# A change to a kernel

A Trainium2 kernel in Tile. Each change is traced through the code before it is run; then its result is given, and at the end why.

## The kernel

This version passes the check below.

~~~python
from collections import deque
from contextlib import ExitStack
import concourse.bass as bass
import concourse.tile as tile
from concourse import mybir
from concourse.masks import make_identity
from concourse._compat import with_exitstack
F32 = mybir.dt.float32
AF = mybir.ActivationFunctionType
ALU = mybir.AluOpType
AX = mybir.AxisListType
P = 128
GB = 4
NEG_INF = -1e30
LN_EPS = 1e-5
@with_exitstack
def tile_cross_attention_block(
    ctx: ExitStack,
    tc: tile.TileContext,
    x: bass.AP,
    c: bass.AP,
    Wq: bass.AP,
    Wk: bass.AP,
    Wv: bass.AP,
    Wo: bass.AP,
    W1: bass.AP,
    W2: bass.AP,
    bq: bass.AP,
    bk: bass.AP,
    b1: bass.AP,
    bv: bass.AP,
    bo: bass.AP,
    b2: bass.AP,
    ln1_g: bass.AP,
    ln1_b: bass.AP,
    ln2_g: bass.AP,
    ln2_b: bass.AP,
    out: bass.AP,
):
    nc = tc.nc
    B, S, D = x.shape
    assert S == P
    DFF = W1.shape[1]
    H = 16
    DK = D // H
    KC = D // P
    FC = DFF // P
    NG = B // GB
    GT = GB * P
    NS = P // 32
    HH = H // 2
    QSCALE = 1.0 / DK ** 0.5
    ctx.enter_context(tc.manual_schedule(engines={mybir.EngineType.PE}))
    const = ctx.enter_context(tc.tile_pool(name="const", bufs=1))
    loads = ctx.enter_context(tc.tile_pool(name="loads", bufs=2))
    proj = ctx.enter_context(tc.tile_pool(name="proj", bufs=2))
    soft = ctx.enter_context(tc.tile_pool(name="soft", bufs=2))
    ffn = ctx.enter_context(tc.tile_pool(name="ffn", bufs=2))
    small = ctx.enter_context(tc.tile_pool(name="small", bufs=4))
    ps_2 = ctx.enter_context(tc.tile_pool(name="ps_2", bufs=2, space=bass.MemoryType.PSUM))
    ps_1 = ctx.enter_context(tc.tile_pool(name="ps_1", bufs=4, space=bass.MemoryType.PSUM))
    def load(g):
        xg = loads.tile([P, GB, D], F32, tag="xg", name=f"xg_{g}")
        cg = loads.tile([P, GB, D], F32, tag="cg", name=f"cg_{g}")
        nc.sync.dma_start(xg, x[g * GB : (g + 1) * GB].rearrange("b p d -> p b d"))
        nc.sync.dma_start(cg, c[g * GB : (g + 1) * GB].rearrange("b p d -> p b d"))
        return xg, cg
    loaded = {0: load(0)}
    def weight(w, name):
        n = w.shape[0] // P
        t = const.tile([P, n, w.shape[1]], F32, tag=name, name=name)
        nc.scalar.dma_start(t, w.rearrange("(k p) n -> p k n", p=P))
        return t
    def column(v, name):
        t = const.tile([P, v.shape[1]], F32, tag=name, name=name)
        nc.scalar.dma_start(t, v)
        return t
    def row(v, name):
        t = const.tile([P, v.shape[1]], F32, tag=name, name=name)
        nc.scalar.dma_start(t, v.to_broadcast([P, v.shape[1]]))
        return t
    ident = const.tile([P, P], F32, tag="ident", name="ident")
    make_identity(nc, ident)
    wq = weight(Wq, "wq")
    wk = weight(Wk, "wk")
    wv = weight(Wv, "wv")
    bq_c = column(bq, "bq_c")
    bk_c = column(bk, "bk_c")
    bv_r = row(bv, "bv_r")
    wo = weight(Wo, "wo")
    bo_r = row(bo, "bo_r")
    g1_r = row(ln1_g, "g1_r")
    be1_r = row(ln1_b, "be1_r")
    w1 = weight(W1, "w1")
    b1_c = column(b1, "b1_c")
    w2 = weight(W2, "w2")
    b2_r = row(b2, "b2_r")
    g2_r = row(ln2_g, "g2_r")
    be2_r = row(ln2_b, "be2_r")
    eps = const.tile([P, 1], F32, tag="eps", name="eps")
    nc.gpsimd.memset(eps, LN_EPS)
    neg = const.tile([P, P], F32, tag="neg", name="neg")
    nc.gpsimd.memset(neg, 0.0)
    nc.gpsimd.affine_select(
        out=neg, in_=neg, compare_op=ALU.is_gt, fill=NEG_INF, base=0,
        pattern=[[-1, P]], channel_multiplier=1,
    )
    live = const.tile([P, 1], F32, tag="live", name="live")
    nc.gpsimd.memset(live, 1.0)
    nc.gpsimd.affine_select(
        out=live, in_=live, compare_op=ALU.is_gt, fill=0.0, base=0,
        pattern=[[0, 1]], channel_multiplier=1,
    )
    half4 = const.tile([P, 2, NS], F32, tag="half4", name="half4")
    half = const.tile([P, 2], F32, tag="half", name="half")
    nc.gpsimd.memset(half4, 1.0)
    for e in range(2):
        nc.gpsimd.affine_select(
            out=half4[:, e, :], in_=half4[:, e, :], compare_op=ALU.is_ge, fill=0.0,
            base=-DK * e, pattern=[[-32, NS]], channel_multiplier=1,
        )
        nc.gpsimd.affine_select(
            out=half4[:, e, :], in_=half4[:, e, :], compare_op=ALU.is_ge, fill=0.0,
            base=DK * e + DK - 1, pattern=[[32, NS]], channel_multiplier=-1,
        )
    nc.vector.tensor_reduce(half, half4, AX.X, ALU.add)
    bkh = const.tile([P, KC, 2], F32, tag="bkh", name="bkh")
    for m in range(KC):
        nc.vector.tensor_scalar(bkh[:, m, :], half, bk_c[:, m : m + 1], None, ALU.mult)
    bqs_c = const.tile([P, KC], F32, tag="bqs_c", name="bqs_c")
    nc.vector.tensor_scalar(bqs_c, bq_c, QSCALE, None, ALU.mult)
    be1b_r = const.tile([P, D], F32, tag="be1b_r", name="be1b_r")
    nc.gpsimd.tensor_tensor(be1b_r, be1_r, b2_r, ALU.add)
    vzs = []
    for i in range(2):
        vz = const.tile([P, GB, HH, 4, DK], F32, tag=f"vz{i}", name=f"vz{i}")
        nc.gpsimd.memset(vz, 0.0)
        vzs.append(vz)
    def bank(name):
        return ps_1.tile([P, 512], F32, tag="ps1", name=name)
    def pair(name):
        return ps_2.tile([P, 2, 512], F32, tag="ps2", name=name)
    states = {}
    dense = deque()
    def add(us, fn, *args):
        dense.append((us, fn, args))
    done_us = [0.0]
    def run_dense(us):
        done_us[0] -= us
        while dense and done_us[0] < 0:
            cost, fn, args = dense.popleft()
            fn(*args)
            done_us[0] += cost
        if not dense:
            done_us[0] = 0.0
    def transposed(src, dst, k, name):
        pt = bank(f"{name}_{k}")
        for b in range(GB):
            nc.tensor.transpose(
                pt[:, b * P : (b + 1) * P], src[:, b, k * P : (k + 1) * P], ident
            )
        nc.scalar.copy(dst[:, k, :], pt)
    def start_group(g):
        st = states[g] = {}
        xg, cg = loaded.pop(g)
        st["xg"], st["cg"] = xg, cg
        st["xT"] = proj.tile([P, KC, GT], F32, tag="xT", name=f"xT_{g}", bufs=1)
        st["cT"] = proj.tile([P, KC, GT], F32, tag="cT", name=f"cT_{g}", bufs=1)
        st["qT"] = proj.tile([P, KC, GT], F32, tag="qT", name=f"qT_{g}")
        st["kT"] = proj.tile([P, KC, 2, GT], F32, tag="kT", name=f"kT_{g}")
        st["vz"] = vzs[g % 2]
        st["xb"] = proj.tile([P, GB, D], F32, tag="xb", name=f"xb_{g}")
        nc.gpsimd.tensor_tensor(
            st["xb"], xg, bo_r[:, None, :].to_broadcast([P, GB, D]), ALU.add
        )
        st["t1"] = ffn.tile([P, GB, D], F32, tag="t1", name=f"t1_{g}")
    def do_transpose(g, which, k):
        st = states[g]
        transposed(st[which + "g"], st[which + "T"], k, f"pt{which}_{g}")
    def do_q(g, m):
        st = states[g]
        pq = bank(f"pq_{g}_{m}")
        for k in range(KC):
            nc.tensor.matmul(
                pq, wq[:, k, m * P : (m + 1) * P], st["xT"][:, k, :],
                start=(k == 0), stop=(k == KC - 1),
            )
        nc.scalar.activation(
            st["qT"][:, m, :], pq, AF.Identity, bias=bqs_c[:, m : m + 1], scale=QSCALE
        )
    def do_k(g, m):
        st = states[g]
        pk = bank(f"pk_{g}_{m}")
        for k in range(KC):
            nc.tensor.matmul(
                pk, wk[:, k, m * P : (m + 1) * P], st["cT"][:, k, :],
                start=(k == 0), stop=(k == KC - 1),
            )
        nc.scalar.activation(
            st["kT"][:, m, 0, :], pk, AF.Identity, bias=bkh[:, m, 0:1], scale=half[:, 0:1]
        )
        nc.vector.tensor_scalar(
            st["kT"][:, m, 1, :], pk, bk_c[:, m : m + 1], half[:, 1:2], ALU.add, ALU.mult
        )
    def do_v(g, b):
        st = states[g]
        pv = bank(f"pv_{g}_{b}")
        for k in range(KC):
            nc.tensor.matmul(
                pv[:, :D], st["cT"][:, k, b * P : (b + 1) * P], wv[:, k, :],
                start=(k == 0), stop=(k == KC - 1),
            )
        nc.vector.tensor_tensor(
            st["vz"][:, b, :, 0:4:3, :],
            pv[:, :D].rearrange("p (r e d) -> p r e d", e=2, d=DK),
            bv_r.rearrange("p (r e d) -> p r e d", e=2, d=DK),
            ALU.add,
        )
    def queue_projections(g):
        add(0.0, start_group, g)
        for k in range(KC):
            add(0.44, do_transpose, g, "x", k)
        for k in range(KC):
            add(0.44, do_transpose, g, "c", k)
        for m in range(KC):
            add(1.72, do_q, g, m)
            add(1.72, do_k, g, m)
        for b in range(GB):
            add(0.86, do_v, g, b)
    def scores(g, b):
        st = states[g]
        cols = slice(b * P, (b + 1) * P)
        sps = [pair(f"pss_{g}_{b}_{t}") for t in range(2)]
        for m in range(KC):
            for r in range(NS):
                strip = slice(32 * r, 32 * r + 32)
                nc.tensor.matmul(
                    sps[r // 2][:, r % 2, m * 256 : (m + 1) * 256].rearrange(
                        "p (e j) -> p e j", e=2
                    ),
                    st["qT"][strip, m, cols],
                    st["kT"][strip, m, :, cols],
                    start=True, stop=True,
                )
        sm = soft.tile([P, H, P], F32, tag="sm", name=f"sm_{g}_{b}")
        nmx = small.tile([P, H], F32, tag="nmx", name=f"nmx_{g}_{b}")
        for t in range(2):
            part = slice(t * HH, (t + 1) * HH)
            nc.vector.tensor_tensor(
                sm[:, part, :],
                sps[t].rearrange("p r (n j) -> p (r n) j", j=P),
                neg[:, None, :].to_broadcast([P, HH, P]),
                ALU.add,
            )
            nc.vector.tensor_reduce(
                nmx[:, part], sm[:, part, :], AX.X, ALU.max, negate=True
            )
            if t == 0:
                nc.gpsimd.tensor_tensor(
                    sm[:, part, :], sm[:, part, :],
                    nmx[:, part, None].to_broadcast([P, HH, P]), ALU.add,
                )
        part = slice(0, HH)
        nc.scalar.activation(sm[:, part, :], sm[:, part, :], AF.Exp)
        for n in range(HH, H):
            nc.scalar.activation(
                sm[:, n, :], sm[:, n, :], AF.Exp, bias=nmx[:, n : n + 1], scale=1.0
            )
        sums = small.tile([P, H], F32, tag="sums", name=f"sums_{g}_{b}")
        for t in range(2):
            part = slice(t * HH, (t + 1) * HH)
            nc.vector.tensor_reduce(sums[:, part], sm[:, part, :], AX.X, ALU.add)
        rs = small.tile([P, KC, NS, 2], F32, tag="rs", name=f"rs_{g}_{b}")
        nc.vector.reciprocal(
            rs.rearrange("p m r e -> p r m e"),
            sums.rearrange("p (r m e) -> p r m e", m=KC, e=2),
        )
        rb = soft.tile([P, H, DK], F32, tag="rb", name=f"rb_{g}_{b}")
        nc.gpsimd.tensor_scalar(
            rb,
            rs.rearrange("p m r e -> p (m r e)")[:, :, None].to_broadcast([P, H, DK]),
            live, 1.0, ALU.mult, ALU.mult,
        )
        st["sm", b], st["rb", b] = sm, rb
    def turn(g, b):
        st = states[g]
        sm = st.pop(("sm", b))
        pT = soft.tile([P, H, P], F32, tag="pT", name=f"pT_{g}_{b}")
        for t in range(2):
            pt = pair(f"ptp_{g}_{b}_{t}")
            for i in range(HH):
                nc.tensor.transpose(
                    pt[:, i // 4, (i % 4) * P : (i % 4 + 1) * P], sm[:, HH * t + i, :], ident
                )
            src = pt.rearrange("p r j -> p (r j)")
            dst = pT[:, HH * t : HH * (t + 1), :].rearrange("p h i -> p (h i)")
            nc.scalar.copy(dst, src)
        st["pT", b] = pT
    def weigh(g, b):
        st = states[g]
        pT, rb = st.pop(("pT", b)), st.pop(("rb", b))
        pr = bank(f"pr_{g}_{b}")
        for m in range(KC):
            nc.tensor.transpose(
                pr[:, m * P : (m + 1) * P],
                rb[:, m * HH : (m + 1) * HH, :].rearrange("p h d -> p (h d)"),
                ident,
            )
        rT = soft.tile([P, KC * P], F32, tag="rT", name=f"rT_{g}_{b}")
        nc.scalar.copy(rT, pr[:, : KC * P])
        pc = bank(f"pc_{g}_{b}")
        for m in range(KC):
            for e in range(2):
                for j in range(NS):
                    nc.tensor.matmul(
                        pc[32 * j : 32 * j + 32, m * P : (m + 1) * P],
                        st["vz"][:, b, 4 * m + j, 2 * e : 2 * e + 2, :].rearrange(
                            "p e d -> p (e d)"
                        ),
                        pT[:, 4 * j + 2 * m + e, :],
                        start=(e == 0), stop=(e == 1),
                    )
        cxT = soft.tile([P, KC * P], F32, tag="cxT", name=f"cxT_{g}_{b}")
        nc.vector.tensor_tensor(cxT, pc[:, : KC * P], rT, ALU.mult)
        st["cxT", b] = cxT
    def attention_out(g, b):
        st = states[g]
        cxT = st.pop(("cxT", b))
        po = bank(f"po_{g}_{b}")
        for k in range(KC):
            nc.tensor.matmul(
                po[:, :D], cxT[:, k * P : (k + 1) * P], wo[:, k, :],
                start=(k == 0), stop=(k == KC - 1),
            )
        t1 = st["t1"][:, b, :]
        nc.vector.tensor_tensor(t1, po[:, :D], st["xb"][:, b, :], ALU.add)
        stats(t1, mv_of(g)[:, 1, b, :], f"st1_{g}_{b}")
    mvs = {}
    def mv_of(g):
        if g not in mvs:
            mvs[g] = small.tile([P, 2, GB, 2], F32, tag="mv", name=f"mv_{g}")
        return mvs[g]
    def stats(t, mv, name):
        bs = small.tile([P, 6], F32, tag="bs", name=name)
        nc.vector.bn_stats(bs, t)
        nc.vector.bn_aggr(mv, bs)
    def norms(g):
        mv = mvs.pop(g)
        lo, hi = (0 if g > 0 else 1), (2 if g < NG else 1)
        sd = small.tile([P, 2, GB, 1], F32, tag="sd", name=f"sd_{g}")
        nb = small.tile([P, 2, GB, 1], F32, tag="nb", name=f"nb_{g}")
        sl = slice(lo, hi)
        nc.scalar.activation(
            sd[:, sl], mv[:, sl, :, 1:2], AF.Sqrt, bias=eps, scale=1.0
        )
        nc.vector.reciprocal(sd[:, sl], sd[:, sl])
        nc.vector.scalar_tensor_tensor(
            nb[:, sl], mv[:, sl, :, 0:1], -1.0, sd[:, sl], ALU.mult, ALU.mult
        )
        if g < NG:
            st = states[g]
            z = st["t1"]
            x1 = ffn.tile([P, GB, D], F32, tag="x1", name=f"x1_{g}", bufs=1)
            x1b = ffn.tile([P, GB, D], F32, tag="x1b", name=f"x1b_{g}")
            for b in range(GB):
                nc.scalar.activation(
                    z[:, b, :], z[:, b, :], AF.Identity,
                    bias=nb[:, 1, b, :], scale=sd[:, 1, b, :],
                )
                nc.gpsimd.tensor_tensor(z[:, b, :], z[:, b, :], g1_r, ALU.mult)
                nc.gpsimd.tensor_tensor(x1[:, b, :], z[:, b, :], be1_r, ALU.add)
            nc.gpsimd.tensor_tensor(
                x1b, z, be1b_r[:, None, :].to_broadcast([P, GB, D]), ALU.add
            )
            st["x1"], st["x1b"] = x1, x1b
            st["x1T"] = ffn.tile([P, KC, GT], F32, tag="x1T", name=f"x1T_{g}")
            st["hT"] = ffn.tile([P, FC, GT], F32, tag="hT", name=f"hT_{g}", bufs=1)
        if g > 0:
            t2 = states[g - 1]["t2"]
            for b in range(GB):
                nc.scalar.activation(
                    t2[:, b, :], t2[:, b, :], AF.Identity,
                    bias=nb[:, 0, b, :], scale=sd[:, 0, b, :],
                )
            nc.gpsimd.tensor_tensor(
                t2, t2, g2_r[:, None, :].to_broadcast([P, GB, D]), ALU.mult
            )
            nc.gpsimd.tensor_tensor(
                t2, t2, be2_r[:, None, :].to_broadcast([P, GB, D]), ALU.add
            )
            nc.gpsimd.dma_start(
                out[(g - 1) * GB : g * GB].rearrange("b p d -> p b d"), t2
            )
            del states[g - 1]
    def do_x1T(g, k):
        st = states[g]
        transposed(st["x1"], st["x1T"], k, f"ptn_{g}")
    def hidden(g, f):
        st = states[g]
        ph = bank(f"ph_{g}_{f}")
        for k in range(KC):
            nc.tensor.matmul(
                ph, w1[:, k, f * P : (f + 1) * P], st["x1T"][:, k, :],
                start=(k == 0), stop=(k == KC - 1),
            )
        nc.scalar.activation(
            st["hT"][:, f, :], ph, AF.Relu, bias=b1_c[:, f : f + 1], scale=1.0
        )
    def second(g, b):
        st = states[g]
        if b == 0:
            st["t2"] = ffn.tile([P, GB, D], F32, tag="t2", name=f"t2_{g}")
        py = bank(f"py_{g}_{b}")
        for f in range(FC):
            nc.tensor.matmul(
                py[:, :D], st["hT"][:, f, b * P : (b + 1) * P], w2[:, f, :],
                start=(f == 0), stop=(f == FC - 1),
            )
        t2 = st["t2"][:, b, :]
        nc.vector.tensor_tensor(t2, py[:, :D], st["x1b"][:, b, :], ALU.add)
        stats(t2, mv_of(g + 1)[:, 0, b, :], f"st2_{g}_{b}")
    def queue_feed_forward(g):
        for k in range(KC):
            add(0.44, do_x1T, g, k)
        for f in range(FC):
            add(1.72, hidden, g, f)
        for b in range(GB):
            add(3.45, second, g, b)
    if NG > 1:
        loaded[1] = load(1)
    queue_projections(0)
    run_dense(1e9)
    done_us[0] = 0.0
    NSEQ = B
    for s in range(NSEQ + 1):
        g, b = divmod(s, GB)
        pg, pb = divmod(s - 1, GB)
        if b == 0 and g + 1 < NG:
            queue_projections(g + 1)
        if b == 1 and g > 0:
            queue_feed_forward(g - 1)
        if s > 0:
            turn(pg, pb)
        run_dense(1.7)
        if s < NSEQ:
            scores(g, b)
        run_dense(1.7)
        if s > 0:
            weigh(pg, pb)
        run_dense(2.6)
        if s > 0:
            attention_out(pg, pb)
            if pb == GB - 1:
                norms(pg)
        if b == 1 and g + 2 < NG:
            loaded[g + 2] = load(g + 2)
        run_dense(4.3)
    run_dense(1e9)
    queue_feed_forward(NG - 1)
    run_dense(1e9)
    norms(NG)
_PLAIN = ["x", "ctx_1024", "L0_xattn_Wq", "L0_xattn_Wk", "L0_xattn_Wv", "L0_xattn_Wo", "L0_xattn_W1", "L0_xattn_W2"]
_COLUMNS = ["L0_xattn_bq", "L0_xattn_bk", "L0_xattn_b1"]
_ROWS = ["L0_xattn_bv", "L0_xattn_bo", "L0_xattn_b2", "L0_xattn_ln1_g", "L0_xattn_ln1_b", "L0_xattn_ln2_g", "L0_xattn_ln2_b"]
_OUTS = [((128, 128, 256), "float32")]
def kernel(**inputs):
    import numpy as _np
    import concourse.bacc as _bacc
    import concourse.tile as _tile
    from concourse import mybir as _mybir
    from concourse.bass_utils import run_bass_kernel_spmd as _run
    nc = _bacc.Bacc("TRN2", target_bir_lowering=False, num_devices=1)
    arrays, args = {}, []
    for name in _PLAIN + _COLUMNS + _ROWS:
        a = _np.asarray(inputs[name])
        if name in _COLUMNS:
            a = a.reshape(-1, P).T
        elif name in _ROWS:
            a = a.reshape(1, -1)
        a = _np.ascontiguousarray(a)
        arrays[f"in_{name}_dram"] = a
        args.append(nc.dram_tensor(f"in_{name}_dram", a.shape, _mybir.dt.from_np(a.dtype), kind="ExternalInput").ap())
    for i, (shape, dtype) in enumerate(_OUTS):
        dt = _mybir.dt.from_np(_np.dtype(dtype))
        args.append(nc.dram_tensor(f"out_{i}_dram", shape, dt, kind="ExternalOutput").ap())
    with _tile.TileContext(nc) as tc:
        tile_cross_attention_block(tc, *args)
    r = _run(nc, [arrays], core_ids=[0])
    got = tuple(r.results[0][f"out_{i}_dram"] for i in range(len(_OUTS)))
    return got[0]
~~~

## The check

Each version is built for the chip and then run in the instruction-level simulator with its race detector on. The run must end, and the outputs must be finite and agree with the reference within bounds. A version can fail by a data race, a semaphore race, a deadlock, NaN or inf, wrong values, a read of memory that it has not written, or a refusal by the build. The simulator fills memory that was never written with NaN and refuses most reads of bytes that still belong to an earlier tile. Tile gives a tile its slot at its first write; tiles of one tag take their slots in the order in which the code first writes them, while other ready work may be reordered; a deadlock over slots is found when the kernel is built.

## Change 1, to the kernel above

~~~diff
--- before.py
+++ after.py
@@ -50,7 +50,10 @@
     NS = P // 32
     HH = H // 2
     QSCALE = 1.0 / DK ** 0.5
-    ctx.enter_context(tc.manual_schedule(engines={mybir.EngineType.PE}))
+    ET = mybir.EngineType
+    ctx.enter_context(
+        tc.manual_schedule(engines={ET.PE, ET.DVE, ET.Activation, ET.Pool})
+    )
     const = ctx.enter_context(tc.tile_pool(name="const", bufs=1))
     loads = ctx.enter_context(tc.tile_pool(name="loads", bufs=2))
     proj = ctx.enter_context(tc.tile_pool(name="proj", bufs=2))
@@ -142,41 +145,50 @@
         return ps_2.tile([P, 2, 512], F32, tag="ps2", name=name)
     states = {}
     dense = deque()
+    later = deque()
     def add(us, fn, *args):
         dense.append((us, fn, args))
-    done_us = [0.0]
-    def run_dense(us):
-        done_us[0] -= us
-        while dense and done_us[0] < 0:
-            cost, fn, args = dense.popleft()
-            fn(*args)
-            done_us[0] += cost
-        if not dense:
-            done_us[0] = 0.0
-    def transposed(src, dst, k, name):
+    def taker(queue):
+        owed = [0.0]
+        def take(us):
+            owed[0] += us
+            while queue and owed[0] > 0:
+                cost, fn, args = queue.popleft()
+                fn(*args)
+                owed[0] -= cost
+            if not queue:
+                owed[0] = min(owed[0], 0.0)
+        return take
+    run_dense, run_later = taker(dense), taker(later)
+    def transposed(src, dst, k, name, on_act=True):
         pt = bank(f"{name}_{k}")
         for b in range(GB):
             nc.tensor.transpose(
                 pt[:, b * P : (b + 1) * P], src[:, b, k * P : (k + 1) * P], ident
             )
-        nc.scalar.copy(dst[:, k, :], pt)
+        if on_act:
+            nc.scalar.copy(dst[:, k, :], pt)
+        else:
+            nc.vector.tensor_copy(dst[:, k, :], pt)
+    def add_bo(g):
+        st = states[g]
+        st["xb"] = proj.tile([P, GB, D], F32, tag="xb", name=f"xb_{g}")
+        nc.gpsimd.tensor_tensor(
+            st["xb"], st["xg"], bo_r[:, None, :].to_broadcast([P, GB, D]), ALU.add
+        )
     def start_group(g):
         st = states[g] = {}
-        xg, cg = loaded.pop(g)
-        st["xg"], st["cg"] = xg, cg
+        st["xg"], st["cg"] = loaded.pop(g)
         st["xT"] = proj.tile([P, KC, GT], F32, tag="xT", name=f"xT_{g}", bufs=1)
         st["cT"] = proj.tile([P, KC, GT], F32, tag="cT", name=f"cT_{g}", bufs=1)
         st["qT"] = proj.tile([P, KC, GT], F32, tag="qT", name=f"qT_{g}")
         st["kT"] = proj.tile([P, KC, 2, GT], F32, tag="kT", name=f"kT_{g}")
         st["vz"] = vzs[g % 2]
-        st["xb"] = proj.tile([P, GB, D], F32, tag="xb", name=f"xb_{g}")
-        nc.gpsimd.tensor_tensor(
-            st["xb"], xg, bo_r[:, None, :].to_broadcast([P, GB, D]), ALU.add
-        )
-        st["t1"] = ffn.tile([P, GB, D], F32, tag="t1", name=f"t1_{g}")
     def do_transpose(g, which, k):
-        st = states[g]
-        transposed(st[which + "g"], st[which + "T"], k, f"pt{which}_{g}")
+        if g not in states:
+            start_group(g)
+        st = states[g]
+        transposed(st[which + "g"], st[which + "T"], k, f"pt{which}_{g}", which == "x")
     def do_q(g, m):
         st = states[g]
         pq = bank(f"pq_{g}_{m}")
@@ -216,12 +228,8 @@
             bv_r.rearrange("p (r e d) -> p r e d", e=2, d=DK),
             ALU.add,
         )
+    TURNS = [(which, k) for which in "xc" for k in range(KC)]
     def queue_projections(g):
-        add(0.0, start_group, g)
-        for k in range(KC):
-            add(0.44, do_transpose, g, "x", k)
-        for k in range(KC):
-            add(0.44, do_transpose, g, "c", k)
         for m in range(KC):
             add(1.72, do_q, g, m)
             add(1.72, do_k, g, m)
@@ -242,38 +250,42 @@
                     st["kT"][strip, m, :, cols],
                     start=True, stop=True,
                 )
-        sm = soft.tile([P, H, P], F32, tag="sm", name=f"sm_{g}_{b}")
-        nmx = small.tile([P, H], F32, tag="nmx", name=f"nmx_{g}_{b}")
+        st["sps", b] = sps
+        st["sm", b] = soft.tile([P, H, P], F32, tag="sm", name=f"sm_{g}_{b}")
+        st["nmx", b] = small.tile([P, H], F32, tag="nmx", name=f"nmx_{g}_{b}")
+    def mask(g, b, t):
+        st = states[g]
+        part = slice(t * HH, (t + 1) * HH)
+        nc.vector.tensor_tensor(
+            st["sm", b][:, part, :],
+            st["sps", b][t].rearrange("p r (n j) -> p (r n) j", j=P),
+            neg[:, None, :].to_broadcast([P, HH, P]),
+            ALU.add,
+        )
+    def maximum(g, b, t):
+        st = states[g]
+        part = slice(t * HH, (t + 1) * HH)
+        sm, nmx = st["sm", b], st["nmx", b]
+        nc.vector.tensor_reduce(nmx[:, part], sm[:, part, :], AX.X, ALU.max, negate=True)
+        nc.gpsimd.tensor_tensor(
+            sm[:, part, :], sm[:, part, :],
+            nmx[:, part, None].to_broadcast([P, HH, P]), ALU.add,
+        )
+    def exponential(g, b, t):
+        sm = states[g]["sm", b]
+        part = slice(t * HH, (t + 1) * HH)
+        nc.scalar.activation(sm[:, part, :], sm[:, part, :], AF.Exp)
+    def sums(g, b):
+        st = states[g]
+        sm = st["sm", b]
+        su = small.tile([P, H], F32, tag="su", name=f"su_{g}_{b}")
         for t in range(2):
             part = slice(t * HH, (t + 1) * HH)
-            nc.vector.tensor_tensor(
-                sm[:, part, :],
-                sps[t].rearrange("p r (n j) -> p (r n) j", j=P),
-                neg[:, None, :].to_broadcast([P, HH, P]),
-                ALU.add,
-            )
-            nc.vector.tensor_reduce(
-                nmx[:, part], sm[:, part, :], AX.X, ALU.max, negate=True
-            )
-            if t == 0:
-                nc.gpsimd.tensor_tensor(
-                    sm[:, part, :], sm[:, part, :],
-                    nmx[:, part, None].to_broadcast([P, HH, P]), ALU.add,
-                )
-        part = slice(0, HH)
-        nc.scalar.activation(sm[:, part, :], sm[:, part, :], AF.Exp)
-        for n in range(HH, H):
-            nc.scalar.activation(
-                sm[:, n, :], sm[:, n, :], AF.Exp, bias=nmx[:, n : n + 1], scale=1.0
-            )
-        sums = small.tile([P, H], F32, tag="sums", name=f"sums_{g}_{b}")
-        for t in range(2):
-            part = slice(t * HH, (t + 1) * HH)
-            nc.vector.tensor_reduce(sums[:, part], sm[:, part, :], AX.X, ALU.add)
+            nc.vector.tensor_reduce(su[:, part], sm[:, part, :], AX.X, ALU.add)
         rs = small.tile([P, KC, NS, 2], F32, tag="rs", name=f"rs_{g}_{b}")
         nc.vector.reciprocal(
             rs.rearrange("p m r e -> p r m e"),
-            sums.rearrange("p (r m e) -> p r m e", m=KC, e=2),
+            su.rearrange("p (r m e) -> p r m e", m=KC, e=2),
         )
         rb = soft.tile([P, H, DK], F32, tag="rb", name=f"rb_{g}_{b}")
         nc.gpsimd.tensor_scalar(
@@ -281,10 +293,10 @@
             rs.rearrange("p m r e -> p (m r e)")[:, :, None].to_broadcast([P, H, DK]),
             live, 1.0, ALU.mult, ALU.mult,
         )
-        st["sm", b], st["rb", b] = sm, rb
+        st["rb", b] = rb
     def turn(g, b):
         st = states[g]
-        sm = st.pop(("sm", b))
+        sm = st["sm", b]
         pT = soft.tile([P, H, P], F32, tag="pT", name=f"pT_{g}_{b}")
         for t in range(2):
             pt = pair(f"ptp_{g}_{b}_{t}")
@@ -292,9 +304,10 @@
                 nc.tensor.transpose(
                     pt[:, i // 4, (i % 4) * P : (i % 4 + 1) * P], sm[:, HH * t + i, :], ident
                 )
-            src = pt.rearrange("p r j -> p (r j)")
-            dst = pT[:, HH * t : HH * (t + 1), :].rearrange("p h i -> p (h i)")
-            nc.scalar.copy(dst, src)
+            nc.scalar.copy(
+                pT[:, HH * t : HH * (t + 1), :].rearrange("p h i -> p (h i)"),
+                pt.rearrange("p r j -> p (r j)"),
+            )
         st["pT", b] = pT
     def weigh(g, b):
         st = states[g]
@@ -320,8 +333,13 @@
                         pT[:, 4 * j + 2 * m + e, :],
                         start=(e == 0), stop=(e == 1),
                     )
+        st["pc", b], st["rT", b] = pc, rT
+    def context(g, b):
+        st = states[g]
         cxT = soft.tile([P, KC * P], F32, tag="cxT", name=f"cxT_{g}_{b}")
-        nc.vector.tensor_tensor(cxT, pc[:, : KC * P], rT, ALU.mult)
+        nc.vector.tensor_tensor(
+            cxT, st.pop(("pc", b))[:, : KC * P], st.pop(("rT", b)), ALU.mult
+        )
         st["cxT", b] = cxT
     def attention_out(g, b):
         st = states[g]
@@ -332,8 +350,13 @@
                 po[:, :D], cxT[:, k * P : (k + 1) * P], wo[:, k, :],
                 start=(k == 0), stop=(k == KC - 1),
             )
+        st["po", b] = po
+    def attention_sum(g, b):
+        st = states[g]
+        if b == 0:
+            st["t1"] = ffn.tile([P, GB, D], F32, tag="t1", name=f"t1_{g}")
         t1 = st["t1"][:, b, :]
-        nc.vector.tensor_tensor(t1, po[:, :D], st["xb"][:, b, :], ALU.add)
+        nc.vector.tensor_tensor(t1, st.pop(("po", b))[:, :D], st["xb"][:, b, :], ALU.add)
         stats(t1, mv_of(g)[:, 1, b, :], f"st1_{g}_{b}")
     mvs = {}
     def mv_of(g):
@@ -344,12 +367,33 @@
         bs = small.tile([P, 6], F32, tag="bs", name=name)
         nc.vector.bn_stats(bs, t)
         nc.vector.bn_aggr(mv, bs)
+    def gain1(g, b):
+        st = states[g]
+        z = st["t1"]
+        nc.gpsimd.tensor_tensor(z[:, b, :], z[:, b, :], g1_r, ALU.mult)
+        nc.gpsimd.tensor_tensor(st["x1"][:, b, :], z[:, b, :], be1_r, ALU.add)
+    def residual1(g):
+        st = states[g]
+        nc.gpsimd.tensor_tensor(
+            st["x1b"], st["t1"], be1b_r[:, None, :].to_broadcast([P, GB, D]), ALU.add
+        )
+    def gain2(g):
+        t2 = states[g]["t2"]
+        nc.gpsimd.tensor_tensor(
+            t2, t2, g2_r[:, None, :].to_broadcast([P, GB, D]), ALU.mult
+        )
+    def store(g):
+        t2 = states[g]["t2"]
+        nc.gpsimd.tensor_tensor(
+            t2, t2, be2_r[:, None, :].to_broadcast([P, GB, D]), ALU.add
+        )
+        nc.gpsimd.dma_start(out[g * GB : (g + 1) * GB].rearrange("b p d -> p b d"), t2)
+        del states[g]
     def norms(g):
         mv = mvs.pop(g)
-        lo, hi = (0 if g > 0 else 1), (2 if g < NG else 1)
+        sl = slice(0 if g > 0 else 1, 2 if g < NG else 1)
         sd = small.tile([P, 2, GB, 1], F32, tag="sd", name=f"sd_{g}")
         nb = small.tile([P, 2, GB, 1], F32, tag="nb", name=f"nb_{g}")
-        sl = slice(lo, hi)
         nc.scalar.activation(
             sd[:, sl], mv[:, sl, :, 1:2], AF.Sqrt, bias=eps, scale=1.0
         )
@@ -359,22 +403,17 @@
         )
         if g < NG:
             st = states[g]
-            z = st["t1"]
-            x1 = ffn.tile([P, GB, D], F32, tag="x1", name=f"x1_{g}", bufs=1)
-            x1b = ffn.tile([P, GB, D], F32, tag="x1b", name=f"x1b_{g}")
+            st["x1"] = ffn.tile([P, GB, D], F32, tag="x1", name=f"x1_{g}", bufs=1)
+            st["x1b"] = ffn.tile([P, GB, D], F32, tag="x1b", name=f"x1b_{g}")
+            st["x1T"] = ffn.tile([P, KC, GT], F32, tag="x1T", name=f"x1T_{g}")
+            st["hT"] = ffn.tile([P, FC, GT], F32, tag="hT", name=f"hT_{g}", bufs=1)
             for b in range(GB):
                 nc.scalar.activation(
-                    z[:, b, :], z[:, b, :], AF.Identity,
+                    st["t1"][:, b, :], st["t1"][:, b, :], AF.Identity,
                     bias=nb[:, 1, b, :], scale=sd[:, 1, b, :],
                 )
-                nc.gpsimd.tensor_tensor(z[:, b, :], z[:, b, :], g1_r, ALU.mult)
-                nc.gpsimd.tensor_tensor(x1[:, b, :], z[:, b, :], be1_r, ALU.add)
-            nc.gpsimd.tensor_tensor(
-                x1b, z, be1b_r[:, None, :].to_broadcast([P, GB, D]), ALU.add
-            )
-            st["x1"], st["x1b"] = x1, x1b
-            st["x1T"] = ffn.tile([P, KC, GT], F32, tag="x1T", name=f"x1T_{g}")
-            st["hT"] = ffn.tile([P, FC, GT], F32, tag="hT", name=f"hT_{g}", bufs=1)
+                gain1(g, b)
+            later.append((2.4, residual1, (g,)))
         if g > 0:
             t2 = states[g - 1]["t2"]
             for b in range(GB):
@@ -382,16 +421,8 @@
                     t2[:, b, :], t2[:, b, :], AF.Identity,
                     bias=nb[:, 0, b, :], scale=sd[:, 0, b, :],
                 )
-            nc.gpsimd.tensor_tensor(
-                t2, t2, g2_r[:, None, :].to_broadcast([P, GB, D]), ALU.mult
-            )
-            nc.gpsimd.tensor_tensor(
-                t2, t2, be2_r[:, None, :].to_broadcast([P, GB, D]), ALU.add
-            )
-            nc.gpsimd.dma_start(
-                out[(g - 1) * GB : g * GB].rearrange("b p d -> p b d"), t2
-            )
-            del states[g - 1]
+            later.append((2.4, gain2, (g - 1,)))
+            later.append((2.4, store, (g - 1,)))
     def do_x1T(g, k):
         st = states[g]
         transposed(st["x1"], st["x1T"], k, f"ptn_{g}")
@@ -406,59 +437,96 @@
         nc.scalar.activation(
             st["hT"][:, f, :], ph, AF.Relu, bias=b1_c[:, f : f + 1], scale=1.0
         )
-    def second(g, b):
-        st = states[g]
-        if b == 0:
+    def second(g, b, part):
+        st = states[g]
+        if b == 0 and part == 0:
             st["t2"] = ffn.tile([P, GB, D], F32, tag="t2", name=f"t2_{g}")
-        py = bank(f"py_{g}_{b}")
-        for f in range(FC):
+        if part == 0:
+            st["py"] = bank(f"py_{g}_{b}")
+        py = st["py"]
+        for f in range(part * FC // 2, (part + 1) * FC // 2):
             nc.tensor.matmul(
                 py[:, :D], st["hT"][:, f, b * P : (b + 1) * P], w2[:, f, :],
                 start=(f == 0), stop=(f == FC - 1),
             )
-        t2 = st["t2"][:, b, :]
-        nc.vector.tensor_tensor(t2, py[:, :D], st["x1b"][:, b, :], ALU.add)
-        stats(t2, mv_of(g + 1)[:, 0, b, :], f"st2_{g}_{b}")
-    def queue_feed_forward(g):
+        if part == 1:
+            t2 = st["t2"][:, b, :]
+            nc.vector.tensor_tensor(t2, py[:, :D], st["x1b"][:, b, :], ALU.add)
+            stats(t2, mv_of(g + 1)[:, 0, b, :], f"st2_{g}_{b}")
+    def queue_feed_forward(g, turned):
         for k in range(KC):
             add(0.44, do_x1T, g, k)
         for f in range(FC):
             add(1.72, hidden, g, f)
         for b in range(GB):
-            add(3.45, second, g, b)
-    if NG > 1:
-        loaded[1] = load(1)
+            for part in range(2):
+                add(1.73, second, g, b, part)
+                if turned < NG and b >= 2:
+                    add(0.44, do_transpose, turned, *TURNS[2 * b - 4 + part])
+    for g in range(min(2, NG)):
+        if g not in loaded:
+            loaded[g] = load(g)
+    for which, k in TURNS:
+        do_transpose(0, which, k)
     queue_projections(0)
-    run_dense(1e9)
-    done_us[0] = 0.0
-    NSEQ = B
-    for s in range(NSEQ + 1):
+    add_bo(0)
+    run_dense(1e6)
+    for which, k in TURNS:
+        if NG > 1:
+            add(0.44, do_transpose, 1, which, k)
+    for s in range(B + 1):
         g, b = divmod(s, GB)
-        pg, pb = divmod(s - 1, GB)
+        now, prev = (g, b), divmod(s - 1, GB)
+        live_now, live_prev = s < B, s > 0
         if b == 0 and g + 1 < NG:
             queue_projections(g + 1)
         if b == 1 and g > 0:
-            queue_feed_forward(g - 1)
-        if s > 0:
-            turn(pg, pb)
-        run_dense(1.7)
-        if s < NSEQ:
-            scores(g, b)
-        run_dense(1.7)
-        if s > 0:
-            weigh(pg, pb)
-        run_dense(2.6)
-        if s > 0:
-            attention_out(pg, pb)
-            if pb == GB - 1:
-                norms(pg)
+            queue_feed_forward(g - 1, g + 2)
+        if b == 1 and g == 0:
+            for which, k in TURNS:
+                if NG > 2:
+                    add(0.44, do_transpose, 2, which, k)
+        if b == 1 and g + 1 < NG:
+            later.append((2.4, add_bo, (g + 1,)))
         if b == 1 and g + 2 < NG:
             loaded[g + 2] = load(g + 2)
-        run_dense(4.3)
-    run_dense(1e9)
-    queue_feed_forward(NG - 1)
-    run_dense(1e9)
+        if live_prev:
+            turn(*prev)
+            sums(*prev)
+        run_dense(1.7)
+        if live_now:
+            scores(*now)
+            mask(*now, 0)
+            maximum(*now, 0)
+        run_dense(1.7)
+        if live_prev:
+            weigh(*prev)
+        if live_now:
+            mask(*now, 1)
+        if live_prev:
+            context(*prev)
+        if live_now:
+            maximum(*now, 1)
+        run_dense(1.7)
+        if live_prev:
+            attention_out(*prev)
+        if live_now:
+            exponential(*now, 0)
+        if live_prev:
+            attention_sum(*prev)
+        run_dense(2.6)
+        if live_now:
+            exponential(*now, 1)
+        if live_prev and prev[1] == GB - 1:
+            norms(prev[0])
+        run_later(5.0)
+        run_dense(2.6)
+    run_dense(1e6)
+    run_later(1e6)
+    queue_feed_forward(NG - 1, NG)
+    run_dense(1e6)
     norms(NG)
+    run_later(1e6)
 _PLAIN = ["x", "ctx_1024", "L0_xattn_Wq", "L0_xattn_Wk", "L0_xattn_Wv", "L0_xattn_Wo", "L0_xattn_W1", "L0_xattn_W2"]
 _COLUMNS = ["L0_xattn_bq", "L0_xattn_bk", "L0_xattn_b1"]
 _ROWS = ["L0_xattn_bv", "L0_xattn_bo", "L0_xattn_b2", "L0_xattn_ln1_g", "L0_xattn_ln1_b", "L0_xattn_ln2_g", "L0_xattn_ln2_b"]
~~~

### Trace

1. Hunks in order.
   - `manual_schedule` now covers PE, DVE, Activation and Pool, so code order becomes issue order on four engines.
   - `taker` makes two queues, `dense` and `later`.
   - `transposed` can copy on VectorE for "c".
   - `add_bo` (tag xb) leaves `start_group`; `start_group` now runs from the first `do_transpose`.
   - `scores` is split into `mask`, `maximum`, `exponential`, `sums` (tags sm, nmx, su, rs, rb; ps2 pairs).
   - `context` and `attention_sum` are split off (ps1 banks pc, po; tag t1).
   - `residual1`, `gain2` and `store` go to `later`.
   - `second` runs in two halves of one bank py.
   - The main loop is reordered.

2. Sizes: B=128, GB=4, NG=32, D=256, KC=2, H=16, HH=8, DK=16. The cost 3.45 suggests FC=8; the input shapes are not printed. For even FC, `range(part * FC // 2, (part + 1) * FC // 2)` covers 0..FC/2-1 and FC/2..FC-1. `start` is at f=0 and `stop` at f=FC-1, so the group is whole.

3. Names before use. `TURNS` is x0, x1, c0, c1. For b=2,3 and part=0,1 the index `2 * b - 4 + part` gives 0,1,2,3. Group 0 is transposed directly, group 1 is queued before the loop, group 2 at s=1, and group g+2 at s=4g+1 for g≥1 (3 at s=5). Every group is covered once. `loaded.pop(g)` needs the load first: 0 and 1 are loaded ahead, and `loaded[g + 2] = load(g + 2)` stands in step s=4g+1 before any `run_dense`. Closed.

4. Does a projection run before its transposes? Projections(g+1) are queued at s=4g; their transposes were queued at 4g-3, or before the loop for group 1. `popleft` keeps the order. The single-slot xT: xT_2 is first written by work queued at s=1, behind projections(1) of s=0, the last readers of xT_1. The same holds for cT.

5. Is `dense` drained in time? Supply per step is 1.7+1.7+1.7+2.6+2.6=10.3, so 41.2 per group. Demand is 6.88+3.44=10.32 for projections, and 0.88+13.76+13.84+1.76=30.24 for the feed-forward: 40.56.
   - s=0: 1.76+10.32=12.08 against 10.3, a remainder near 1.8, finished in s=1. `scores(1,0)` comes at s=4.
   - Middle: at the end of s=4g+3 the 40.56 has met 41.2 less an overshoot under 1.73, so at most an item or two remains.
   - `norms(g)` at s=4g+4 follows 7.7 more of supply, and FIFO places the remnant first. All `second(g-1, ...)` are then out, so `mvs.pop(g)` finds both halves written, and no later call recreates that mv. Sufficient.

6. The shared vz buffers. `do_v(g+1)` writes the buffer that `weigh(g-1,3)` reads at s=4g. Before that `weigh` only two calls of 1.7 run. With an empty queue and `owed` at most 0 they emit at most one q and one k; `do_v` stands behind four such items. Later writes are ordered behind the reads by Tile. `do_v(g+1,0)` is out by about s=4g+1, well before `weigh(g+1,0)` at 4g+5.

7. The `later` queue. At s=4g, `norms(g-1)` appends residual1, gain2 and store; 5.0 becomes 2.6, 0.2, -2.2, so all three run in that step. At s=4g+1, -2.2+5=2.8 lets `add_bo(g+1)` run. Can `second(g-1)` read x1b before `residual1(g-1)`? The feed-forward is queued one step later, so no. Does `store` delete a state still in use? It follows every `second` of that group by step 5. For g=0, `norms(0)` at s=4 appends only residual1.

8. `add_bo(g+1)` needs `states[g+1]` at s=4g+1. Its transposes left the queue by about s=4g, ahead of projections(g+1). It reads xg_{g+1}, while `load(g+2)` takes the slot of xg_g, whose readers (transposes and `add_bo(g)`) were emitted earlier. xb_{g+1} takes the slot of xb_{g-1}, last read by `attention_sum(g-1,3)` at s=4g. `attention_sum(g+1,0)` reads it at 4g+5.

9. Can the ps2 pairs lock in-order queues? In a step `turn(prev)` takes two pairs, both freed by ACT copies emitted at once. `scores(now)` takes both next, freed by `mask(now,0)` and `mask(now,1)`. The next `turn` comes after both masks. Each release stands earlier in code than the request, and no mask needs anything from a later `turn`. No cycle.

10. The ps1 banks, four slots. pc lives from `weigh` to `context`, with no new bank between; po lives until `attention_sum`, also with none between. py may stay open over a break with pt, pr, pc or po, yet pt, pr and po have their readers already emitted. Unfinished banks number at most py, pr and pc together. Slots come from a free pool, so one is available. The open py accumulation owns its bank, and the PSUM page of the Trainium skill confines `first_mm` clearing to the output's own bank, so other groups cannot clear it.

11. SBUF slots under in-order issue. sm_now is first written in `mask(now,0)`; of two slots, the older was last read by the earlier `turn` and `sums`. rb is written in `sums(prev)` and read by `weigh(prev)` in the same step. rT goes to `context` in the same step. t1_g starts at 4g+1, after `residual1(g-1)` at 4g. x1_g (one slot) starts at 4g+4, after `do_x1T(g-1)`. hT_g follows `second(g-1)`. The t2 and x1b pairs alternate with finished owners. su replaces sums at the same size, so space does not grow.

12. Softmax values. Both halves now add nmx on GpSimd, and `exponential` uses no bias; the earlier code biased the second half in the activation, so nothing is subtracted twice. Code order per half is mask, maximum, exponential; sums and turn follow next step. Row 0 is fully masked: -1e30 minus its maximum is finite, and `live` zeroes it.

13. Legality. `nc.vector.tensor_copy(dst[:, k, :], pt)` reads PSUM and writes SBUF in fp32, which VectorE may do. The GpSimd operands sm, nmx, xg, t1, t2 are all SBUF. Is a same-engine read after write, such as `su`, left unguarded? The DVE page says queue order alone is unsafe, but Tile tracks these dependencies; manual order changes only the sequence. The body of `manual_schedule` is not printed.

14. The tail. At s=128, `live_now` is false; `turn`, `sums`, `weigh` and the rest run for (31,3), then `norms(31)`. The flush emits residual1(31) and store(30) before `queue_feed_forward(NG - 1, NG)`, which queues no transposes. `norms(32)` takes mv half 0 and the last `run_later` stores group 31. All 32 groups are stored.

15. Weighing. No fault was found. The riskiest new access is the read of `st["x1b"]` in `second`, now dependent on the deferred `residual1`; `run_later(5.0)` in the `norms` step closes it. The remaining doubt is a slot cycle around the split py, which the free pool and the early readers of pt, pr and po speak against. The forecast is that the version passes.

Verdict before the run: it passes the check (chance of passing: 85 in 100).

### Result

The version passed the check.

## Why change 1 passed

A near version deadlocked:

~~~text
DeadlockException: Deadlock detected!
Tile xg_4_1225 (needed by I-1227, InstDMACopy from kernel.py::68) is waiting for a slot of tag 'xg' of pool 'loads' (bufs=2); all of that tag's slots are held by xg_2_297, xg_3_713.
Tile cg_5_1738 (needed by I-1740, InstDMACopy from kernel.py::69) is waiting for a slot of tag 'cg' of pool 'loads' (bufs=2); all of that tag's slots are held by cg_3_714, cg_4_1226.
Tile xb_2_356 (needed by I-419, InstTensorTensor from kernel.py::175) is waiting for a slot of tag 'xb' of pool 'proj' (bufs=2); all of that tag's slots are held by xb_0_159, xb_1_224.
[cut]
~~~

From that version to this one:

~~~diff
--- before.py
+++ after.py
@@ -173,4 +173,5 @@
     def add_bo(g):
         st = states[g]
+        st["xb"] = proj.tile([P, GB, D], F32, tag="xb", name=f"xb_{g}")
         nc.gpsimd.tensor_tensor(
             st["xb"], st["xg"], bo_r[:, None, :].to_broadcast([P, GB, D]), ALU.add
@@ -184,7 +185,4 @@
         st["kT"] = proj.tile([P, KC, 2, GT], F32, tag="kT", name=f"kT_{g}")
         st["vz"] = vzs[g % 2]
-        st["xb"] = proj.tile([P, GB, D], F32, tag="xb", name=f"xb_{g}")
-        st["t1"] = ffn.tile([P, GB, D], F32, tag="t1", name=f"t1_{g}")
-        later.append((2.4, add_bo, (g,)))
     def do_transpose(g, which, k):
         if g not in states:
@@ -356,4 +354,6 @@
     def attention_sum(g, b):
         st = states[g]
+        if b == 0:
+            st["t1"] = ffn.tile([P, GB, D], F32, tag="t1", name=f"t1_{g}")
         t1 = st["t1"][:, b, :]
         nc.vector.tensor_tensor(t1, st.pop(("po", b))[:, :D], st["xb"][:, b, :], ALU.add)
@@ -470,6 +470,6 @@
         do_transpose(0, which, k)
     queue_projections(0)
+    add_bo(0)
     run_dense(1e6)
-    run_later(1e6)
     for which, k in TURNS:
         if NG > 1:
@@ -487,4 +487,6 @@
                 if NG > 2:
                     add(0.44, do_transpose, 2, which, k)
+        if b == 1 and g + 1 < NG:
+            later.append((2.4, add_bo, (g + 1,)))
         if b == 1 and g + 2 < NG:
             loaded[g + 2] = load(g + 2)
~~~

Four engines now issue in code order, so a Pool instruction waiting for a slot blocks every Pool instruction behind it. The easiest break is `add_bo`, the first write of an xb tile, in a tag with `bufs=2`.

In the near version `start_group` itself appended `add_bo`. Transposes of group 2 are queued at s=1, so that addition was likely emitted at s=1. The message shows xb_2 waiting while xb_0 and xb_1 hold both slots. xb_0 is last read by `attention_sum(0, 3)` at s=4. That needs the Pool additions of `maximum` for the group's later batches, which stand behind `add_bo(2)`. This closes the cycle. The waits of xg_4 and cg_5 are likely downstream: xg_2 still has `add_bo(2)` as a reader.

Here `later.append((2.4, add_bo, (g + 1,)))` stands under `b == 1`. Thus `add_bo(2)` comes at s=5, after the last read of xb_0 at s=4. In general xb_{g+1} is written at s=4g+1 and its slot's old tile is last read at s=4g. `add_bo(0)` before the loop serves group 0.

Moving `proj.tile` alone would not decide it, since the slot is given at first write (a rule of the check's text). The in-order cycle is read from the code and fits the message.

On a chip. No chip run of this version is shown, and a pass in the simulator leaves that open.

The trace in hindsight. The forecast was right. Step 8 decided it: it compares the write of xb_{g+1} at s=4g+1 with the read of xb_{g-1} at s=4g, and covers the readers of xg_g before `load(g + 2)`. It did not spell out that an early Pool write would also block `maximum`.

Step 14 is false in "The flush emits residual1(31) and store(30)". At s=128 `run_later(5.0)` starts from 0 and goes 2.6, 0.2, -2.2, so `residual1(31)`, `gain2(30)` and `store(30)` are emitted there and the flush finds the queue empty.

Step 2 took FC=8 from a cost, and step 13 rested on the unprinted body of `manual_schedule`. The pass settles the slot doubt of step 10 and shows no race in the simulator.

To carry over. When a change puts several engines in manual order and defers work through a queue, compare the step at which each deferred instruction first writes a tile with the step of the last read of the tile whose slot it needs, and check whether that read depends on later instructions of the same engine.
